# A change to a kernel

A Trainium2 kernel in Tile for eight cores. Each change is traced through the code before it is run; then its result is given, and at the end why.

## The inputs

From the reference program:

~~~python
kernel_name = 'mk_vit_tower_d1_tok_img768_r4_b78b77'
~~~

The reference program's inputs, by name, type and shape, before any split over the cores:

~~~text
x: bfloat16 [64, 12, 224, 224]
L0_tok_channel_weights: bfloat16 [12, 192]
L0_attn_Wqkv_w: bfloat16 [192, 576]
L0_attn_Wqkv_b: bfloat16 [576]
L0_attn_sel_w: bfloat16 [192, 2]
L0_attn_sel_b: bfloat16 [2]
L0_attn_out_w: bfloat16 [192, 192]
L0_attn_out_b: bfloat16 [192]
L0_attn_temperature: bfloat16 [1]
L0_ffn_in_weight: bfloat16 [768, 192]
L0_ffn_in_bias: bfloat16 [768]
L0_ffn_out_weight: bfloat16 [768, 192]
~~~

## The kernel

This version passes the check below. Parts that the changes do not touch are left out, as marked.

~~~python
import ml_dtypes
import numpy as np
import concourse.bass as bass
from concourse import mybir
from concourse.replica_groups import get_cc_xor_peer_info
BF = mybir.dt.bfloat16
F32 = mybir.dt.float32
U32 = mybir.dt.uint32
AF = mybir.ActivationFunctionType
OP = mybir.AluOpType
AX = mybir.AxisListType
PSUM = bass.MemoryType.PSUM
GROUPS = (2, 2, 2, 2)
NB = 8
E = 192
HID = 768
NT = 196
NH = 12
TOP = 14
EPS = 1e-5
NEG = -3.0e38
def input_shard_spec():
    return {"x": (("core_a", "core_b", "hbm"), None, None, None)}
class Consts:
    def __init__(self, np_dtype, rows):
        self.parts, self.at, self.width, self.np_dtype, self.rows = [], {}, 0, np_dtype, rows
    def add(self, name, a):
        a = np.asarray(a, np.float32)
        full = np.zeros((self.rows, a.shape[1]), np.float32)
        full[: a.shape[0]] = a
        self.at[name] = (self.width, a.shape)
        self.parts.append(full)
        self.width += a.shape[1]
    def load(self, nc, pool, dt, name, eng):
        arr = np.concatenate(self.parts, 1).astype(self.np_dtype)
        dram = nc.inline_tensor(arr)
        self.tile = pool.tile([self.rows, self.width], dt, name=name)
        eng.dma_start(out=self.tile[:], in_=dram[:, :])
    def __getitem__(self, name):
        o, (p, w) = self.at[name]
        return self.tile[:p, o:o + w]
def make_consts():
    bf = ml_dtypes.bfloat16
    cb = Consts(bf, 128)
    cb.add("S1", np.arange(112)[:, None] // 8 == np.arange(14)[None, :])
    ind = np.zeros((128, 14))
    for j in range(14):
        lo = j * 16 if j < 7 else 16 + (j - 7) * 16
        ind[lo:lo + 16, j] = 1
    cb.add("ind", ind)
    cb.add("mask7", np.arange(84)[:, None] // 12 == np.arange(7)[None, :])
    hm = np.arange(96)[:, None] // 16 == np.arange(6)[None, :]
    cb.add("hmq", 0.25 * hm)
    cb.add("hm12", np.concatenate([np.arange(96)[:, None] // 16 + 6 * a == np.arange(12)[None, :] for a in range(2)], 1))
    cb.add("ident", np.eye(128))
    cb.add("iota", np.tile(np.concatenate([np.arange(0, 196, 2), np.arange(1, 196, 2)])[None], (128, 1)))
    cs = Consts(bf, 13)
    cs.add("rep", np.arange(12)[:, None] == np.arange(84)[None, :] % 12)
    rh = np.zeros((13, 45))
    rl = np.zeros((13, 45))
    for c in range(12):
        rh[c, c] = rh[c, 12 + c] = 1
        rl[c, 32 + c] = 1
    rh[12, 24] = 1
    rl[12, 44] = 1
    cs.add("reph", rh)
    cs.add("repl", rl)
    p1 = np.zeros((12, 128))
    p2 = np.zeros((12, 128))
    for c in range(12):
        p1[c, 45 + c] = p1[c, 57 + c] = 1
        p2[c, c] = 1
    cs.add("place1", p1)
    cs.add("place2", p2)
    e = np.zeros((1, 128))
    e[0, 82] = 1
    cs.add("e82", e)
    e = np.zeros((1, 128))
    e[0, 12] = 1
    cs.add("e12", e)
    cs.add("ones", np.ones((8, 128)))
    cf = Consts(np.float32, 98)
    cf.add("identf", np.eye(98))
    cf.add("tok", 2 * np.arange(98)[:, None] + np.arange(2)[None, :])
    cf.add("bmask", np.eye(8))
    return cb, cs, cf
BIAS = 0.006
WARM = 8.0
FLOOR = 3300
class Stream:
    def __init__(self, gen, prio, t):
        self.gen, self.prio, self.ready = gen, prio, t
        self.want = next(gen)
class Interleave:
    LAT = 0.25
    def __init__(self, pools):
        self.engine, self.events, self.streams, self.table = {}, {}, [], None
        self.free = {k: [(0.0, i) for i in range(n)] for k, n in pools.items()}
        self.released, self.signalled, self.now = [], [], 0.0
        self.streamed, self.filler = [], None
    def spawn(self, gen, prio):
        self.streams.append(Stream(gen, prio, self.now))
    def release(self, pool, idx):
        self.released.append((pool, idx))
    def signal(self, ev):
        self.signalled.append(ev)
    def start(self, s):
# ... lines 108 to 114 left out
        if "acq" in o:
            if not self.free[o["acq"]]:
                return None
            t = max(t, min(self.free[o["acq"]])[0])
        if eng:
            t = max(t, self.engine.get(eng, 0.0))
        tab = o.get("tab")
        if tab and tab != self.table:
            t += 1.3
        return t
    def keep_warm(self, until):
        t, n = self.engine.get("PE", 1.5), 0
        while True:
            seen = sum(c for a, c in self.streamed if a > t - 3.4)
            gap = until - t
            if t < WARM:
                if gap < 0.45:
                    break
                d = 0.43
            else:
                if gap < 0.3 and seen > FLOOR:
                    break
                d = 0.265
            if seen > 4600 and t >= WARM:
                t += 0.1
            else:
                n += 1
                self.streamed.append((t, 512))
                t += d
        if n:
            self.engine["PE"] = t
            slots = [x for x in self.free["b"] if x[0] <= t]
            if slots:
                self.filler(min(slots)[1], n)
        return max(t, until)
    def run(self):
        while self.streams:
            best = None
            for s in self.streams:
                t = self.start(s)
# ... lines 155 to 184 left out
class Pass(float):
    cols = 0
def pe(n, cols, rows=128):
    t = Pass(n * max(0.0265, cols / 1950.0 + 0.0025))
    t.cols = n * cols * rows / 128.0
    return t
def dve(cols, n=1):
    return n * (0.07 + cols / 960.0)
def act(cols, n=1):
    return n * (0.055 + cols / 1200.0)
def pool_(cols, n=1):
    return n * (0.12 + cols / 600.0)
def kernel(tc, ins, outs):
# ... lines 198 to 202 left out
    V, A, G, T = nc.vector, nc.scalar, nc.gpsimd, nc.tensor
    pid = nc.sync.partition_id()
    cb, cs, cf = make_consts()
    NG = len(GROUPS)
    bases = [sum(GROUPS[:i]) for i in range(NG)]
    XB = 4
    with tc.sbuf_pool(name="x", bufs=1) as xp, tc.sbuf_pool(name="w", bufs=1) as wp, \
            tc.tile_pool(name="ps", bufs=1, space=PSUM) as pp:
        def bank(i, shape, dt=F32):
            return pp.tile(shape, dt, name=f"b{i}")
        spare = wp.tile([128, 640], BF, name="spare")
# ... lines 214 to 216 left out
        def load_x(m):
            xt.append(xp.tile([112, 12, 448], BF, name=f"x{m % XB}"))
            nc.sync.dma_start(out=xt[m][:], in_=xv[:, m * 12:(m + 1) * 12, :])
        load_x(0)
        cw = wp.tile([12, E], BF, name="cw")
# ... lines 222 to 225 left out
        selw = wp.tile([96, 2, 2], BF, name="selw")
        G.dma_start(out=selw[:], in_=selw_d.rearrange("(a p) t -> p a t", p=96))
        sc_b = wp.tile([128, 3], BF, name="sc_b")
        G.dma_start(out=sc_b[:, 0:2], in_=selb_d.rearrange("(o t) -> o t", o=1).broadcast_to([128, 2]))
        G.dma_start(out=sc_b[:, 2:3], in_=temp_d.rearrange("(o t) -> o t", o=1).broadcast_to([128, 1]))
        wqkv = wp.tile([96, 2, 576], BF, name="wqkv")
        w1 = wp.tile([128, 6, E], BF, name="w1")
        w2 = wp.tile([128, 6, E], BF, name="w2")
        wo = wp.tile([96, 2, E], BF, name="wo")
        nc.scalar.dma_start(out=w1[:], in_=w1_d.rearrange("(p a) f -> p a f", p=128))
        nc.scalar.dma_start(out=wqkv[:], in_=wqkv_d.rearrange("(a p) f -> p a f", p=96))
        nc.scalar.dma_start(out=w2[:], in_=w2_d.rearrange("(p a) f -> p a f", p=128))
        nc.scalar.dma_start(out=wo[:], in_=wo_d.rearrange("(a p) f -> p a f", p=96))
        b1 = wp.tile([128, 6], BF, name="b1")
        G.dma_start(out=b1[:], in_=b1_d.rearrange("(p a) -> p a", p=128))
        bqkv = wp.tile([96, 6], BF, name="bqkv")
        G.dma_start(out=bqkv[:], in_=bqkv_d.rearrange("(a p) -> p a", p=96))
        bo = wp.tile([1, E], BF, name="bo")
        G.dma_start(out=bo[:], in_=bo_d.rearrange("(o t) -> o t", o=1))
        for m in range(1, XB):
            load_x(m)
        h1s, Es, TTs, TCs, bds, CTs, lnTs, Us = [], [], [], [], [], [], [], {}
        for i in range(2):
            t = wp.tile([128, 2, 4, 128], BF, name=f"h1_{i}")
            G.memset(t[:, :, :, 84:128], 0.0)
            h1s.append(t)
        mhalf = wp.tile([128, 8], F32, name="mhalf")
        G.memset(mhalf[:], -0.5)
        for i, n in enumerate(GROUPS):
            t = wp.tile([84, n * 392 + 64], BF, name=f"E_{i}")
            G.memset(t[:, n * 392:], 0.0)
            Es.append(t)
            t = wp.tile([98, n, 2, 128], BF, name=f"TT_{i}")
            G.memset(t[:, :, :, 24:32], 0.0)
# ... lines 260 to 264 left out
            t = wp.tile([98, n, 2, 4, 32], BF, name=f"TC_{i}")
            V.memset(t[:, :, :, :, 12:32], 0.0)
            V.memset(t[:, :, :, :, 12:13], 1.0)
            TCs.append(t)
            t = wp.tile([128, 3, n, 32], BF, name=f"CT_{i}")
            V.memset(t[:], 0.0)
            CTs.append(t)
            t = wp.tile([97, 2, n * 32], BF, name=f"lnT_{i}")
            V.memset(t[96:97, :, :], 1.0)
            lnTs.append(t)
            bds.append(wp.tile([n, n, 32], BF, name=f"bd_{i}"))
            for m0 in range(0, n, 2):
                t = wp.tile([128, min(2, n - m0), 12, TOP], BF, name=f"U_{i}_{m0}")
                V.memset(t[:], 0.0)
                Us[i, m0] = t
        rv = wp.tile([98, 8, NB, 2 * E], BF, name="rv")
        og = rv[:, 0].rearrange("p m (k e) -> p m k e", k=2)
        ov = out.rearrange("b (p k) e -> p b (k e)", k=2)
        il = Interleave({"b": 6, "po": 1, "h1": 2, "gd": 2})
        def filler(i, n):
            t = bank(i, [128, 512])
            for _ in range(n):
                T.matmul(out=t[:], lhsT=spare[:, 0:128], rhs=spare[:, 128:640], start=True, stop=True)
        il.filler = filler
        W = {}
        def channel_weights():
            cwm = wp.tile([12, 2], F32, name="cwm")
            yield "DVE", 1.0, dict(at=5.0)
            V.tensor_reduce(out=cwm[:, 0:1], in_=cw[:], axis=AX.X, op=OP.add)
            V.tensor_scalar(out=cwm[:, 1:2], in0=cwm[:, 0:1], scalar1=1.0 / E, scalar2=None, op0=OP.mult)
            cwcf = wp.tile([12, E], F32, name="cwcf")
            V.tensor_scalar(out=cwcf[:], in0=cw[:], scalar1=cwm[:, 1:2], scalar2=None, op0=OP.subtract)
            cwc = wp.tile([12, E], BF, name="cwc")
            V.tensor_copy(out=cwc[:], in_=cwcf[:])
            i = yield "PE", 0.2, dict(acq="b")
            pt = bank(i, [96, 2, 12])
            for a in range(2):
                T.transpose(out=pt[:, a, :], in_=cwcf[:, a * 96:(a + 1) * 96], identity=cf["identf"][:12, :12])
            yield "DVE", 0.8, dict(at=7.0)
            cTf = wp.tile([96, 2, 12], F32, name="cTf")
            V.tensor_copy(out=cTf[:], in_=pt[:])
            cT = wp.tile([96, 2, 2, 12], BF, name="cT")
            V.tensor_copy(out=cT[:, :, 0, :], in_=cTf[:])
            V.tensor_tensor(out=cT[:, :, 1, :], in0=cTf[:], in1=cT[:, :, 0, :], op=OP.subtract)
            dsel = wp.tile([96, 2], F32, name="dsel")
            V.tensor_tensor(out=dsel[:], in0=selw[:, :, 1], in1=selw[:, :, 0], op=OP.subtract)
            il.release("b", i)
            W.update(cwc=cwc, cT=cT)
            il.signal("cT")
            i = yield "PE", 0.4, dict(acq="b")
            pq = bank(i, [12, 16])
            for a in range(2):
                T.matmul(out=pq[:, 0:12], lhsT=cTf[:, a, :], rhs=cTf[:, a, :], start=a == 0, stop=a == 1)
            for a in range(2):
                T.matmul(out=pq[:, 12:13], lhsT=cTf[:, a, :], rhs=dsel[:, a:a + 1], start=a == 0, stop=a == 1)
            yield "DVE", 0.8, {}
            mq = wp.tile([12, 13], F32, name="mq")
            V.tensor_scalar(out=mq[:, 0:12], in0=pq[:, 0:12], scalar1=1.0 / E, scalar2=None, op0=OP.mult)
            V.tensor_copy(out=mq[:, 12:13], in_=pq[:, 12:13])
            w3s = wp.tile([12, 50], BF, name="w3s")
            V.memset(w3s[:, 25:37], 0.0)
            V.tensor_copy(out=w3s[:, 0:12], in_=cb["ident"][0:12, 0:12])
            V.tensor_copy(out=w3s[:, 12:25], in_=mq[:])
            V.tensor_tensor(out=w3s[:, 37:50], in0=mq[:], in1=w3s[:, 12:25], op=OP.subtract)
            il.release("b", i)
            i = yield "PE", 0.1, dict(acq="b")
            p3 = bank(i, [84, 50])
            T.matmul(out=p3[:], lhsT=cs["rep"], rhs=w3s[:], start=True, stop=True)
            yield "DVE", 0.6, {}
            w3 = wp.tile([84, 50], BF, name="w3")
            V.tensor_copy(out=w3[:], in_=p3[:])
            sc = wp.tile([128, 3], F32, name="sc")
            V.tensor_copy(out=sc[:, 2:3], in_=sc_b[:, 2:3])
            V.reciprocal(out=sc[:, 0:1], in_=sc[:, 2:3])
            V.tensor_tensor(out=sc[:, 2:3], in0=sc_b[:, 1:2], in1=sc_b[:, 0:1], op=OP.subtract)
            V.tensor_tensor(out=sc[:, 1:2], in0=sc[:, 2:3], in1=sc[:, 0:1], op=OP.mult)
            il.release("b", i)
            W.update(w3=w3, sc=sc)
            il.signal("w3")
        def setup():
            EX = wp.tile([128, 4, 6, TOP], BF, name="EX")
            W["EX"] = EX
            yield "Pool", 2.5, dict(at=6.0)
            G.tensor_scalar(out=EX[:], in0=cb["ident"].rearrange("p (m s) -> p m s", m=4)[:, :, :TOP].unsqueeze(2).to_broadcast([128, 4, 6, TOP]),
                            scalar1=-100.0, scalar2=None, op0=OP.mult)
            for i, n in enumerate(GROUPS):
                G.tensor_scalar(out=bds[i][:], in0=cf["bmask"][:n, :n].unsqueeze(2).to_broadcast([n, n, 32]), scalar1=-1.0, scalar2=None, op0=OP.mult)
            il.signal("EX")
        def ffn_weights():
            cTp = wp.tile([97, 2, 128], BF, name="cTp")
            w1b = wp.tile([128, 6, 97], BF, name="w1b")
            w1t = wp.tile([97, 2, HID], BF, name="w1t")
            wf1 = wp.tile([128, HID], BF, name="wf1")
            wres = wp.tile([128, 193], BF, name="wres")
            W.update(w1t=w1t, wf1=wf1, wres=wres)
            yield "DVE", 0.7, dict(need=["cT"], at=9.0)
            V.memset(cTp[:], 0.0)
            V.memset(cTp[96:97, 1, 81:82], 1.0)
# ... lines 363 to 394 left out
        def attention_weights():
            aq = wp.tile([96, 2, 13], F32, name="aq")
            ak = wp.tile([96, 2, 12], F32, name="ak")
            av = wp.tile([96, 2, 32], BF, name="av")
            akm = wp.tile([96, 2, 6, 12], F32, name="akm")
            avm = wp.tile([96, 2, 12, 32], BF, name="avm")
            gh = wp.tile([13, 2, 144], BF, name="gh")
            gbig = wp.tile([45, 12, 45], BF, name="gbig")
            fh = wp.tile([128, 3, E], BF, name="fh")
# ... lines 404 to 449 left out
            for t in range(3):
                i = yield "PE", 0.3, dict(acq="b")
                pw = bank(i, [128, E])
                for hc in range(2):
                    T.matmul(out=pw[:], lhsT=avm[:, hc, 4 * t:4 * t + 4, :], rhs=wo[:, hc, :], start=hc == 0, stop=hc == 1 and t > 0)
                if t == 0:
                    T.matmul(out=pw[:], lhsT=cs["e12"], rhs=bo[:], start=False, stop=True)
                yield "Act", 0.3, {}
                A.copy(out=fh[:, t, :], in_=pw[:])
                il.release("b", i)
            il.signal("fh")
        def pool_image(g, m, s):
            gm = bases[g] + m
            i = yield "PE", pe(12, 14, 112), dict(acq="b", at=9.0 + 3.65 * gm if gm else 5.8)
            xm = xt[gm]
            p1 = bank(i, [128, 2, 14, 12])
            for c in range(12):
                if c and c % 3 == 0:
                    yield "PE", pe(12, 14, 112), dict(chain=True)
                for jh in range(2):
                    for r in range(2):
                        T.matmul(out=p1[:, jh, :, c], lhsT=xm[:, c, r * 224 + jh * 96:r * 224 + jh * 96 + 128],
                                 rhs=cb["S1"], start=r == 0, stop=r == 1)
            if gm + XB < NB:
                load_x(gm + XB)
            h = yield "Act", act(336), dict(acq="h1")
            hh = h1s[h]
            p1v = p1.rearrange("p a (b i) c -> p (a b) (i c)", b=2)
            A.copy(out=hh[:, 0, :, 0:84], in_=p1v)
            yield "DVE", dve(336), {}
            V.tensor_tensor(out=hh[:, 1, :, 0:84], in0=p1v, in1=hh[:, 0, :, 0:84], op=OP.subtract)
            il.release("b", i)
            if m == 0:
                s["p2i"] = yield "PE", pe(8, 7), dict(acq="b")
                s["p2"] = bank(s["p2i"], [128, s["n"], 2, 14])
                il.signal(("p2", g))
            else:
                yield "PE", pe(8, 7), dict(need=[("p2", g)])
            for ih in range(2):
                for jh in range(2):
                    for l in range(2):
                        T.matmul(out=s["p2"][:, m, ih, jh * 7:(jh + 1) * 7], lhsT=hh[:, l, jh * 2 + ih, :],
                                 rhs=cb["ind"][:, jh * 7:(jh + 1) * 7], start=l == 0, stop=l == 1)
            il.release("h1", h)
            il.signal(("pooled", g, m))
        def expand(g, s):
            n, Et = s["n"], Es[g]
            yield "Act", act(28 * n), dict(need=[("pooled", g, m) for m in range(n)])
            hi2 = wp.tile([84, n, 2, 14], BF, name=f"hi2_{g}")
            lo2 = wp.tile([84, n, 2, 14], BF, name=f"lo2_{g}")
            p2 = s["p2"]
            A.copy(out=hi2[:], in_=p2[:84])
            yield "DVE", dve(28 * n), {}
            V.tensor_tensor(out=lo2[:], in0=p2[:84], in1=hi2[:], op=OP.subtract)
            il.release("b", s["p2i"])
            Ev = Et[:, :n * 392].rearrange("p (m l i a j) -> p m l i a j", m=n, l=2, i=2, a=7)
            mk = cb["mask7"].unsqueeze(1).unsqueeze(3).to_broadcast([84, n, 7, 14])
            def half(eng, l, src, ih):
                eng.tensor_tensor(out=Ev[:, :, l, ih], in0=src[:, :, ih, :].unsqueeze(2).to_broadcast([84, n, 7, 14]), in1=mk, op=OP.mult)
            def low():
                yield "Pool", pool_(98 * n), {}
                half(G, 1, lo2, 0)
                yield "Pool", pool_(98 * n), {}
                half(G, 1, lo2, 1)
                il.signal(("Elo", g))
            il.spawn(low(), s["prio"])
            yield "DVE", dve(49 * n, 2), {}
            half(V, 0, hi2, 0)
            half(V, 0, hi2, 1)
            i = yield "PE", pe(6 * n, 25, 84), dict(acq="b", need=[("Elo", g), "w3"])
            p3 = bank(i, [128, n, 2, 25])
            w3 = W["w3"]
            for m in range(n):
                for k in range(2):
                    hi = Et[:, bass.ds(m * 392 + k, 128, step=2)]
                    lo = Et[:, bass.ds(m * 392 + 196 + k, 128, step=2)]
                    T.matmul(out=p3[:, m, k, :], lhsT=hi, rhs=w3[:, 0:25], start=True, stop=False)
                    T.matmul(out=p3[:, m, k, :], lhsT=hi, rhs=w3[:, 25:50], start=False, stop=False)
                    T.matmul(out=p3[:, m, k, :], lhsT=lo, rhs=w3[:, 0:25], start=False, stop=True)
            yield "Act", act(50 * n), {}
            pk = wp.tile([98, n, 2, 25], F32, name=f"pk_{g}")
            A.copy(out=pk[:], in_=p3[:98])
            il.release("b", i)
            yield "DVE", dve(24 * n, 2) + 0.3, {}
            pr = wp.tile([98, n, 2, 12], F32, name=f"pr_{g}")
            V.tensor_tensor(out=pr[:], in0=pk[:, :, :, 0:12], in1=pk[:, :, :, 12:24], op=OP.mult)
            stt = wp.tile([98, 9, n, 2], F32, name=f"st_{g}")
            var, ve, rstd, s1, t1, t2, rr, r2, dd = [stt[:, i] for i in range(9)]
            V.tensor_reduce(out=var, in_=pr[:], axis=AX.X, op=OP.add)
            V.tensor_scalar(out=ve, in0=var, scalar1=EPS, scalar2=None, op0=OP.add)
            yield "Pool", 0.1 + 0.41 * n, {}
            mh = mhalf[:98, :2 * n].rearrange("p (a b) -> p a b", b=2)
            G.tensor_tensor(out=rstd, in0=ve, in1=mh, op=OP.pow)
            ddT = wp.tile([98, 2, n], F32, name=f"ddT_{g}")
            s.update(pk=pk, var=var, rstd=rstd, s1=s1, t2=t2, rr=rr, r2=r2, dd=dd, mh=mh, ddT=ddT)
            il.spawn(features(g, s), s["prio"])
            yield "DVE", 0.3, {}
# ... lines 547 to 556 left out
            v16 = wp.tile([n, 16], F32, name=f"v16_{g}")
            i16 = wp.tile([n, 16], U32, name=f"i16_{g}")
            dw_ = wp.tile([n, 196], F32, name=f"dw_{g}")
            V.max(out=v16[:, 0:8], in_=pdf)
            V.match_replace(out=dw_[:], in_to_replace=v16[:, 0:8], in_values=pdf, imm_value=NEG)
            V.max_index(out=i16[:, 0:8], in_max=v16[:, 0:8], in_values=pdf)
            V.max(out=v16[:, 8:16], in_=dw_[:])
            V.max_index(out=i16[:, 8:16], in_max=v16[:, 8:16], in_values=dw_[:])
            bd = bds[g]
            V.tensor_tensor(out=bd[:, :, 0:TOP], in0=i16[:, 0:TOP].unsqueeze(1).to_broadcast([n, n, TOP]),
                            in1=cf["bmask"][:n, :n].unsqueeze(2).to_broadcast([n, n, TOP]), op=OP.mult)
            il.release("b", i)
            R = s["R"]
            i = yield "PE", 0.2, dict(acq="b", need=["EX"])
            pi = bank(i, [128, R + 1])
            T.matmul(out=pi[:, 0:R], lhsT=cs["ones"][:n, :], rhs=bd[:], start=True, stop=True)
            T.matmul(out=pi[:R, R:R + 1], lhsT=bd[:], rhs=cs["ones"][:n, 0:1], start=True, stop=True)
            yield "DVE", dve(32 * n, 2) + 0.1, {}
            S = wp.tile([98, 2, n, 32], BF, name=f"S_{g}")
            for k in range(2):
                V.tensor_scalar(out=S[:, k], in0=pi[:98, 0:R].rearrange("p (m s) -> p m s", m=n), scalar1=cf["tok"][:, k:k + 1], scalar2=None, op0=OP.is_equal)
            ic = wp.tile([R, 1], F32, name=f"ic_{g}")
            V.tensor_copy(out=ic[:], in_=pi[:R, R:R + 1])
            il.release("b", i)
            s.update(S=S, ic=ic)
            il.signal(("S", g))
            il.spawn(masks(g, s), s["prio"])
            TT = TTs[g]
            i = yield "PE", pe(2 * n, 32, 98), dict(acq="b", need=[("TT", g)])
            pt = bank(i, [128, n, 32])
            for m in range(n):
                for k in range(2):
                    T.matmul(out=pt[:, m, :], lhsT=TT[:, m, k, :], rhs=S[:, k, m, :], start=k == 0, stop=k == 1)
            il.signal(("gathered", g))
            yield "DVE", dve(32 * n), {}
            Ts = wp.tile([83, n, 32], BF, name=f"Ts_{g}")
# ... lines 593 to 603 left out
            hs = wp.tile([R, 193], F32, name=f"hs_{g}")
# ... lines 605 to 608 left out
        def features(g, s):
            n, TT, TC = s["n"], TTs[g], TCs[g]
            pk, rstd, s1, t2, var, rr, r2, dd, mh = [s[k] for k in ("pk", "rstd", "s1", "t2", "var", "rr", "r2", "dd", "mh")]
            P_ = pk[:, :, :, 0:12]
            pn = wp.tile([98, n, 2, 12], F32, name=f"pn_{g}")
# ... lines 614 to 620 left out
            def tanh():
                yield "Act", 0.1, dict(need=[("dd", g)])
                A.activation(out=dd, in_=s["ddT"].rearrange("p k n -> p n k"), func=AF.Tanh, scale=0.5)
                il.signal(("tanh", g))
# ... lines 625 to 629 left out
            G.tensor_tensor(out=f(57, 69), in0=P_, in1=f(45, 57), op=OP.subtract)
            yield "Pool", pool_(24 * n, 4), {}
            G.tensor_copy(out=f(0, 12), in_=pn[:])
            G.tensor_copy(out=f(32, 44), in_=pn[:])
            G.tensor_tensor(out=f(12, 24), in0=pn[:], in1=f(0, 12), op=OP.subtract)
            G.tensor_tensor(out=f(69, 81), in0=P_, in1=r2.unsqueeze(3).to_broadcast([98, n, 2, 12]), op=OP.mult)
            yield "Pool", 0.15 + pool_(96 * n), dict(need=[("tanh", g)])
            G.tensor_scalar(out=f(82, 83), in0=dd.unsqueeze(3), scalar1=0.5, scalar2=0.5, op0=OP.mult, op1=OP.add)
            il.signal(("TT", g))
            G.tensor_copy(out=TC.rearrange("p n k b c -> p (n k) b c")[:, :, :, 0:12],
                          in_=pn.rearrange("p n k c -> p (n k) c").unsqueeze(2).to_broadcast([98, 2 * n, 4, 12]))
        def masks(g, s):
            n, R, S, ic, TT = s["n"], s["R"], s["S"], s["ic"], TTs[g]
            io = cb["iota"][:R, :].rearrange("p (k t) -> p k t", k=2)
            kp = wp.tile([98, n, 2], F32, name=f"kp_{g}")
            mb = wp.tile([R, 2, 98], BF, name=f"mb_{g}")
            ST = wp.tile([R, 2, 98], BF, name=f"ST_{g}")
            yield "DVE", dve(64 * n) + 0.3, {}
            V.tensor_reduce(out=kp.rearrange("p n k -> p k n"), in_=S[:], axis=AX.X, op=OP.add)
            V.tensor_scalar(out=kp[:], in0=kp[:], scalar1=-1.0, scalar2=1.0, op0=OP.mult, op1=OP.add)
            V.tensor_scalar(out=mb[:], in0=io, scalar1=ic[:], scalar2=100.0, op0=OP.is_gt, op1=OP.mult)
            s.update(mb=mb, ST=ST)
            il.signal(("mb", g))
            yield "Pool", pool_(74 * n), dict(need=[("gathered", g)])
            G.tensor_tensor(out=TT[:, :, :, 45:82], in0=TT[:, :, :, 45:82], in1=kp.unsqueeze(3).to_broadcast([98, n, 2, 37]), op=OP.mult)
            i = yield "PE", pe(2 * n, 98, 98), dict(acq="b")
            pT = bank(i, [128, n, 2, 98], BF)
            for m in range(n):
                for k in range(2):
                    T.transpose(out=pT[:, m, k, :], in_=TT[:, m, k, :], identity=cb["ident"][:98, :98])
            yield "Act", act(196 * n), {}
            T2 = wp.tile([128, n, 2, 98], BF, name=f"T2_{g}")
            A.copy(out=T2[:], in_=pT[:])
            il.release("b", i)
            s["T2"] = T2
            il.signal(("T2", g))
            for m0 in range(0, n, 2):
                il.spawn(dense(g, m0, min(2, n - m0), s), s["prio"] + 50)
            yield "Pool", 0.75, {}
            G.tensor_scalar(out=ST[:], in0=io, scalar1=ic[:], scalar2=None, op0=OP.is_equal)
            il.signal(("ST", g))
        def attend(g, m0, nn, s):
            Ts, CT, TC = s["Ts"], CTs[g], TCs[g]
            i = yield "PE", pe(12, TOP * nn, 45), dict(acq="b", need=["gbig"])
            pu = bank(i, [45, nn, 12, TOP])
            for h in range(NH):
                T.matmul(out=pu[:, :, h, :], lhsT=W["gbig"][:, h, :], rhs=Ts[0:45, m0:m0 + nn, 0:TOP], start=True, stop=True)
            U = Us[g, m0]
            yield "Act", act(168 * nn), {}
            A.copy(out=U[0:45], in_=pu[:])
            yield "DVE", dve(168 * nn), {}
            V.tensor_tensor(out=U[32:45], in0=pu[32:45], in1=U[32:45], op=OP.subtract)
            il.release("b", i)
            for a in range(nn):
                il.spawn(softmax(g, m0 + a, a, U, s), s["prio"])
            i = None
            for a in range(nn):
                if a == 0:
                    i = yield "PE", pe(2, 168, 98), dict(need=[("at", g, m0 + a)], acq="b")
                    pc = bank(i, [128, nn, 168])
                else:
                    yield "PE", pe(2, 168, 98), dict(need=[("at", g, m0 + a)])
                for k in range(2):
                    T.matmul(out=pc[:, a, :], lhsT=TC[:, m0 + a, k].rearrange("p b c -> p (b c)"), rhs=s["at", m0 + a][:, k, :], start=k == 0, stop=k == 1)
            pcv = pc.rearrange("p m (t b j) -> p b m t j", t=3, b=4)
            def part(b):
                o = CT[32 * b:32 * b + 13, :, m0:m0 + nn, 0:TOP].rearrange("p t m j -> p m t j")
                if b % 2:
                    A.copy(out=o, in_=pcv[32 * b:32 * b + 13, b])
                else:
                    V.tensor_copy(out=o, in_=pcv[32 * b:32 * b + 13, b])
            yield "DVE", dve(42 * nn, 2), {}
            for b in range(4):
                part(b)
            il.engine["Act"] = il.engine.get("Act", 0.0) + act(42 * nn, 2)
            il.release("b", i)
            il.signal(("CT", g, m0))
        def softmax(g, m, a, U, s):
            R = s["R"]
            i = yield "PE", pe(4, 196, 96), dict(acq="b", need=[("mb", g), ("T2", g)])
            ps = bank(i, [84, 2, 196])
            for q in range(2):
                T.matmul(out=ps[:, q, :], lhsT=W["EX"][:R, m], rhs=s["mb"][:], start=True, stop=False)
                T.matmul(out=ps[:, q, :], lhsT=U[:, a, q * 6:(q + 1) * 6, :], rhs=s["T2"][:, m], start=False, stop=True)
            yield "DVE", dve(392), {}
            nm = wp.tile([84, 2], F32, name=f"nm_{g}_{m}")
            V.tensor_reduce(out=nm[:], in_=ps[:], axis=AX.X, op=OP.max, negate=True)
            yield "Act", act(196, 2) + 0.2, dict(tab="X")
            ex = wp.tile([84, 2, 196], BF, name=f"ex_{g}_{m}")
            sm = wp.tile([84, 2], F32, name=f"sm_{g}_{m}")
            for q in range(2):
                A.activation(out=ex[:, q, :], in_=ps[:, q, :], func=AF.Exp, bias=nm[:, q:q + 1], accum_out=sm[:, q:q + 1])
            il.release("b", i)
            yield "DVE", 0.5, {}
            V.reciprocal(out=sm[:], in_=sm[:])
            dg = wp.tile([84, 2, 84], BF, name=f"dg_{g}_{m}")
            for q in range(2):
                V.tensor_scalar(out=dg[:, q, :], in0=cb["ident"][:84, :84], scalar1=sm[:, q:q + 1], scalar2=None, op0=OP.mult)
            i = yield "PE", pe(4, 84, 84), dict(acq="b")
            pe_ = bank(i, [98, 2, 168])
            for q in range(2):
                for k in range(2):
                    T.matmul(out=pe_[:, k, q * 84:(q + 1) * 84], lhsT=ex[:, q, k * 98:(k + 1) * 98], rhs=dg[:, q, :], start=True, stop=True)
            at = wp.tile([98, 2, 168], BF, name=f"at_{g}_{m}")
            if a % 2:
                yield "Act", act(336), {}
                A.copy(out=at[:], in_=pe_[:])
            else:
                yield "DVE", dve(336), {}
                V.tensor_copy(out=at[:], in_=pe_[:])
            il.release("b", i)
            s["at", m] = at
            il.signal(("at", g, m))
        def selected(g, s):
# ... lines 744 to 751 left out
            h2 = wp.tile([R, E], F32, name=f"h2_{g}")
            V.scalar_tensor_tensor(out=h2[:], in0=pz[:], scalar=hs[:, 192:193], in1=hs[:, 0:E], op0=OP.mult, op1=OP.add)
            il.release("b", i)
            bs = wp.tile([R, 10], F32, name=f"bs_{g}")
# ... lines 756 to 761 left out
            ln = wp.tile([R, E], BF, name=f"ln_{g}")
# ... lines 763 to 770 left out
            gs = wp.tile([128, 6, R], BF, name=f"gs_{g}")
# ... lines 772 to 788 left out
            os_ = wp.tile([R, E], BF, name=f"os_{g}")
# ... lines 790 to 793 left out
        def dense(g, m0, nn, s):
            T2, base = s["T2"], s["base"]
            e = yield None, 0.0, dict(acq="gd")
            gd = wp.tile([128, 6, nn, 2, 98], BF, name=f"gd_{e}")
            def hidden(c):
                i = yield "PE", pe(1, 196 * nn), dict(acq="b", need=["wf1"])
                ph1 = bank(i, [128, nn, 2, 98])
                T.matmul(out=ph1[:], lhsT=W["wf1"][:, c * 128:(c + 1) * 128], rhs=T2[:, m0:m0 + nn], start=True, stop=True)
                yield "Act", act(196 * nn), dict(tab="G")
                A.activation(out=gd[:, c], in_=ph1[:], func=AF.Gelu)
                il.release("b", i)
                il.signal(("gd", g, m0, c))
                if c + 2 < 6:
                    il.spawn(hidden(c + 2), s["prio"] + 50)
            il.spawn(hidden(0), s["prio"] + 50)
            il.spawn(hidden(1), s["prio"] + 50)
            j = yield "PE", pe(2 * nn, 192), dict(acq="po", need=["wf1"])
            pz = [pp.tile([98, 2, E], F32, name=f"po{j}_{a}") for a in range(nn)]
            for a in range(nn):
                for k in range(2):
                    T.matmul(out=pz[a][:, k, :], lhsT=T2[:, m0 + a, k, :], rhs=W["wres"][:, 0:E], start=k == 0, stop=False)
            for c in range(6):
                yield "PE", pe(2 * nn, 192), dict(need=[("gd", g, m0, c)])
                for a in range(nn):
                    for k in range(2):
                        T.matmul(out=pz[a][:, k, :], lhsT=gd[:, c, a, k, :], rhs=w2[:, c, :], start=False, stop=False)
            il.release("gd", e)
            yield "PE", pe(2 * nn, 192) + 0.2, dict(need=[("os", g), ("ST", g)])
            for a in range(nn):
                r = slice(32 * (m0 + a), 32 * (m0 + a) + 32)
                for k in range(2):
                    T.matmul(out=pz[a][:, k, :], lhsT=s["ST"][r, k, :], rhs=s["os"][r, :], start=False, stop=k == 1)
            yield "DVE", dve(384), {}
            for a in range(nn):
                (A.copy if a % 2 else V.tensor_copy)(out=og[:, base + m0 + a], in_=pz[a][:])
            il.engine["Act"] = il.engine.get("Act", 0.0) + act(384)
            il.release("po", j)
            il.signal(("og", g, m0))
        def sender(cc, g, s):
            n = s["n"]
            yield "Pool", 1.0, dict(need=[("og", g, m0) for m0 in range(0, n, 2)])
            send(nc, tc, cc, g, s["base"], n, rv, ov, pid)
        with tc.collective(replica_groups=[list(range(8))], shared_outs=[rv[:]], sems=NG) as cc, tc.manual_schedule(engines=ENGINES):
            il.spawn(channel_weights(), 0)
            il.spawn(setup(), 5)
            il.spawn(ffn_weights(), 45)
            il.spawn(attention_weights(), 50)
            for g, n in enumerate(GROUPS):
                s = dict(n=n, base=bases[g], R=32 * n, prio=10 * (g + 1))
                for m in range(n):
                    il.spawn(pool_image(g, m, s), 10 * (g + 1) + m)
                il.spawn(expand(g, s), s["prio"])
                il.spawn(sender(cc, g, s), 0)
            il.run()
ENGINES = {mybir.EngineType.PE, mybir.EngineType.Activation, mybir.EngineType.DVE, mybir.EngineType.Pool, mybir.EngineType.SP}
def send(nc, tc, cc, i, base, n, rv, ov, pid):
    for arm in tc.SwitchCoreId([mybir.EngineType.Pool], n=256):
        rank = arm.logical % 8
        if rank == 0:
            if i == 0:
                cc.wait_entry_barrier(synchronizes=[rv[:, r] for r in range(1, 8)])
            total = 0
            for r in range(1, 8):
                info = get_cc_xor_peer_info(arm.logical + r, xor_bit=r, node_id_4=arm.node_id_4)
                total += bin(info.peer_dma_mask).count("1")
            cc.wait_inc(cc.sems[i], total, acquire=[rv[:, r, base:base + n, :] for r in range(1, 8)])
        else:
            info = get_cc_xor_peer_info(arm.logical, xor_bit=rank, node_id_4=arm.node_id_4)
            cc.remote_dma(rv[:, rank, base:base + n, :], rv[:, 0, base:base + n, :], remote_sem=cc.sems[i],
                          pid=info.peer_pid, routing_id=info.peer_routing_id, dma_engine_mask=info.peer_dma_mask)
    for r in range(8):
        nc.sync.dma_start(out=ov[:, r * NB + base:r * NB + base + n, :], in_=rv[:, r, base:base + n, :], cond=pid == 0, cond_hint=False)
~~~

## The check

Each version is built for the chip and then run in the instruction-level simulator with its race detector on. The run must end, and the outputs must be finite and agree with the reference within bounds. A version can fail by a data race, a semaphore race, a deadlock, NaN or inf, wrong values, a read of memory that it has not written, or a refusal by the build. The simulator fills memory that was never written with NaN and refuses most reads of bytes that still belong to an earlier tile. Tile gives a tile its slot at its first write; tiles of one tag take their slots in the order in which the code first writes them, while other ready work may be reordered; a deadlock over slots is found when the kernel is built. The race detector takes semaphore waits and drains, with what follows from them, as order. Queue order serves between TensorE's matmuls and transposes, except in the row-tile case below; on another engine it does not order a compute instruction's write after an earlier compute instruction's read, whatever the distance. It also counts as data races, when nothing orders them, two engines on one PSUM bank and 32-partition quadrant, reads included; two matmuls from different row tiles of one tiling mode into one bank and quadrant; and two Pool instructions in which different Q7 cores both read or both write the same 16 partitions, the cores being counted from each operand's start partition. A wait on an engine's compute instruction covers its earlier compute instructions. Most reads of SBUF or PSUM bytes last written under another tensor's name are refused, padding included.

## Change 1, to the kernel above

~~~diff
--- before.py
+++ after.py
@@ -42,7 +42,7 @@
 def make_consts():
     bf = ml_dtypes.bfloat16
     cb = Consts(bf, 128)
-    cb.add("S1", np.arange(112)[:, None] // 8 == np.arange(14)[None, :])
+    cb.add("S1", np.arange(112)[:, None] // 8 == np.arange(28)[None, :])
     ind = np.zeros((128, 14))
     for j in range(14):
         lo = j * 16 if j < 7 else 16 + (j - 7) * 16
@@ -86,7 +86,7 @@
     return cb, cs, cf
 BIAS = 0.006
 WARM = 8.0
-FLOOR = 3300
+DPRIO = 25
 class Stream:
     def __init__(self, gen, prio, t):
         self.gen, self.prio, self.ready = gen, prio, t
@@ -124,23 +124,14 @@
         return t
     def keep_warm(self, until):
         t, n = self.engine.get("PE", 1.5), 0
-        while True:
+        while until - t > 0.45:
             seen = sum(c for a, c in self.streamed if a > t - 3.4)
-            gap = until - t
-            if t < WARM:
-                if gap < 0.45:
-                    break
-                d = 0.43
-            else:
-                if gap < 0.3 and seen > FLOOR:
-                    break
-                d = 0.265
-            if seen > 4600 and t >= WARM:
+            if seen > 4600:
                 t += 0.1
             else:
                 n += 1
                 self.streamed.append((t, 512))
-                t += d
+                t += 0.43 if t < WARM else 0.265
         if n:
             self.engine["PE"] = t
             slots = [x for x in self.free["b"] if x[0] <= t]
@@ -244,7 +235,7 @@
         G.dma_start(out=bo[:], in_=bo_d.rearrange("(o t) -> o t", o=1))
         for m in range(1, XB):
             load_x(m)
-        h1s, Es, TTs, TCs, bds, CTs, lnTs, Us = [], [], [], [], [], [], [], {}
+        h1s, Es, TTs, TCs, bds, CTs, lnTs, iws, Us = [], [], [], [], [], [], [], [], {}
         for i in range(2):
             t = wp.tile([128, 2, 4, 128], BF, name=f"h1_{i}")
             G.memset(t[:, :, :, 84:128], 0.0)
@@ -273,9 +264,14 @@
             V.memset(t[96:97, :, :], 1.0)
             lnTs.append(t)
             bds.append(wp.tile([n, n, 32], BF, name=f"bd_{i}"))
+            t = wp.tile([n, 128], BF, name=f"iw_{i}")
+            V.memset(t[:], -1.0)
+            iws.append(t)
             for m0 in range(0, n, 2):
                 t = wp.tile([128, min(2, n - m0), 12, TOP], BF, name=f"U_{i}_{m0}")
                 V.memset(t[:], 0.0)
+                G.tensor_scalar(out=t[96:128], in0=cb["ident"][96:128, 96:96 + TOP].unsqueeze(1).unsqueeze(1).to_broadcast([32, min(2, n - m0), 12, TOP]),
+                                scalar1=-100.0, scalar2=None, op0=OP.mult)
                 Us[i, m0] = t
         rv = wp.tile([98, 8, NB, 2 * E], BF, name="rv")
         og = rv[:, 0].rearrange("p m (k e) -> p m k e", k=2)
@@ -342,11 +338,7 @@
             W.update(w3=w3, sc=sc)
             il.signal("w3")
         def setup():
-            EX = wp.tile([128, 4, 6, TOP], BF, name="EX")
-            W["EX"] = EX
-            yield "Pool", 2.5, dict(at=6.0)
-            G.tensor_scalar(out=EX[:], in0=cb["ident"].rearrange("p (m s) -> p m s", m=4)[:, :, :TOP].unsqueeze(2).to_broadcast([128, 4, 6, TOP]),
-                            scalar1=-100.0, scalar2=None, op0=OP.mult)
+            yield "Pool", 1.0, dict(at=6.0)
             for i, n in enumerate(GROUPS):
                 G.tensor_scalar(out=bds[i][:], in0=cf["bmask"][:n, :n].unsqueeze(2).to_broadcast([n, n, 32]), scalar1=-1.0, scalar2=None, op0=OP.mult)
             il.signal("EX")
@@ -460,21 +452,21 @@
             il.signal("fh")
         def pool_image(g, m, s):
             gm = bases[g] + m
-            i = yield "PE", pe(12, 14, 112), dict(acq="b", at=9.0 + 3.65 * gm if gm else 5.8)
+            i = yield "PE", pe(12, 28, 112), dict(acq="b", at=9.0 + 3.65 * gm if gm else 5.8)
             xm = xt[gm]
-            p1 = bank(i, [128, 2, 14, 12])
+            p1 = bank(i, [128, 3, 14, 12])
             for c in range(12):
                 if c and c % 3 == 0:
-                    yield "PE", pe(12, 14, 112), dict(chain=True)
+                    yield "PE", pe(12, 28, 112), dict(chain=True)
                 for jh in range(2):
                     for r in range(2):
-                        T.matmul(out=p1[:, jh, :, c], lhsT=xm[:, c, r * 224 + jh * 96:r * 224 + jh * 96 + 128],
+                        T.matmul(out=p1[:, jh:jh + 2].rearrange("p a i c -> p (a i) c")[:, :, c], lhsT=xm[:, c, r * 224 + jh * 96:r * 224 + jh * 96 + 128],
                                  rhs=cb["S1"], start=r == 0, stop=r == 1)
             if gm + XB < NB:
                 load_x(gm + XB)
             h = yield "Act", act(336), dict(acq="h1")
             hh = h1s[h]
-            p1v = p1.rearrange("p a (b i) c -> p (a b) (i c)", b=2)
+            p1v = p1[:, 0:2].rearrange("p a (b i) c -> p (a b) (i c)", b=2)
             A.copy(out=hh[:, 0, :, 0:84], in_=p1v)
             yield "DVE", dve(336), {}
             V.tensor_tensor(out=hh[:, 1, :, 0:84], in0=p1v, in1=hh[:, 0, :, 0:84], op=OP.subtract)
@@ -494,12 +486,11 @@
             il.signal(("pooled", g, m))
         def expand(g, s):
             n, Et = s["n"], Es[g]
-            yield "Act", act(28 * n), dict(need=[("pooled", g, m) for m in range(n)])
+            yield "DVE", dve(28 * n, 2), dict(need=[("pooled", g, m) for m in range(n)])
             hi2 = wp.tile([84, n, 2, 14], BF, name=f"hi2_{g}")
             lo2 = wp.tile([84, n, 2, 14], BF, name=f"lo2_{g}")
             p2 = s["p2"]
-            A.copy(out=hi2[:], in_=p2[:84])
-            yield "DVE", dve(28 * n), {}
+            V.tensor_copy(out=hi2[:], in_=p2[:84])
             V.tensor_tensor(out=lo2[:], in0=p2[:84], in1=hi2[:], op=OP.subtract)
             il.release("b", s["p2i"])
             Ev = Et[:, :n * 392].rearrange("p (m l i a j) -> p m l i a j", m=n, l=2, i=2, a=7)
@@ -526,11 +517,10 @@
                     T.matmul(out=p3[:, m, k, :], lhsT=hi, rhs=w3[:, 0:25], start=True, stop=False)
                     T.matmul(out=p3[:, m, k, :], lhsT=hi, rhs=w3[:, 25:50], start=False, stop=False)
                     T.matmul(out=p3[:, m, k, :], lhsT=lo, rhs=w3[:, 0:25], start=False, stop=True)
-            yield "Act", act(50 * n), {}
+            yield "DVE", dve(24 * n, 3) + 0.4, {}
             pk = wp.tile([98, n, 2, 25], F32, name=f"pk_{g}")
-            A.copy(out=pk[:], in_=p3[:98])
-            il.release("b", i)
-            yield "DVE", dve(24 * n, 2) + 0.3, {}
+            V.tensor_copy(out=pk[:], in_=p3[:98])
+            il.release("b", i)
             pr = wp.tile([98, n, 2, 12], F32, name=f"pr_{g}")
             V.tensor_tensor(out=pr[:], in0=pk[:, :, :, 0:12], in1=pk[:, :, :, 12:24], op=OP.mult)
             stt = wp.tile([98, 9, n, 2], F32, name=f"st_{g}")
@@ -565,18 +555,21 @@
             bd = bds[g]
             V.tensor_tensor(out=bd[:, :, 0:TOP], in0=i16[:, 0:TOP].unsqueeze(1).to_broadcast([n, n, TOP]),
                             in1=cf["bmask"][:n, :n].unsqueeze(2).to_broadcast([n, n, TOP]), op=OP.mult)
+            iw = iws[g]
+            V.tensor_copy(out=iw[:, 96:96 + TOP], in_=i16[:, 0:TOP])
             il.release("b", i)
             R = s["R"]
             i = yield "PE", 0.2, dict(acq="b", need=["EX"])
-            pi = bank(i, [128, R + 1])
+            pi = bank(i, [128, R + 1 + n])
+            T.matmul(out=pi[:, R + 1:R + 1 + n], lhsT=iw[:], rhs=cb["ident"][:n, :n], start=True, stop=True)
             T.matmul(out=pi[:, 0:R], lhsT=cs["ones"][:n, :], rhs=bd[:], start=True, stop=True)
             T.matmul(out=pi[:R, R:R + 1], lhsT=bd[:], rhs=cs["ones"][:n, 0:1], start=True, stop=True)
             yield "DVE", dve(32 * n, 2) + 0.1, {}
             S = wp.tile([98, 2, n, 32], BF, name=f"S_{g}")
             for k in range(2):
                 V.tensor_scalar(out=S[:, k], in0=pi[:98, 0:R].rearrange("p (m s) -> p m s", m=n), scalar1=cf["tok"][:, k:k + 1], scalar2=None, op0=OP.is_equal)
-            ic = wp.tile([R, 1], F32, name=f"ic_{g}")
-            V.tensor_copy(out=ic[:], in_=pi[:R, R:R + 1])
+            ic = wp.tile([128, 1 + n], F32, name=f"ic_{g}")
+            V.tensor_copy(out=ic[:], in_=pi[:, R:R + 1 + n])
             il.release("b", i)
             s.update(S=S, ic=ic)
             il.signal(("S", g))
@@ -636,23 +629,12 @@
             yield "Pool", 0.15 + pool_(96 * n), dict(need=[("tanh", g)])
             G.tensor_scalar(out=f(82, 83), in0=dd.unsqueeze(3), scalar1=0.5, scalar2=0.5, op0=OP.mult, op1=OP.add)
             il.signal(("TT", g))
+            il.spawn(keys(g, s), s["prio"])
             G.tensor_copy(out=TC.rearrange("p n k b c -> p (n k) b c")[:, :, :, 0:12],
                           in_=pn.rearrange("p n k c -> p (n k) c").unsqueeze(2).to_broadcast([98, 2 * n, 4, 12]))
-        def masks(g, s):
-            n, R, S, ic, TT = s["n"], s["R"], s["S"], s["ic"], TTs[g]
-            io = cb["iota"][:R, :].rearrange("p (k t) -> p k t", k=2)
-            kp = wp.tile([98, n, 2], F32, name=f"kp_{g}")
-            mb = wp.tile([R, 2, 98], BF, name=f"mb_{g}")
-            ST = wp.tile([R, 2, 98], BF, name=f"ST_{g}")
-            yield "DVE", dve(64 * n) + 0.3, {}
-            V.tensor_reduce(out=kp.rearrange("p n k -> p k n"), in_=S[:], axis=AX.X, op=OP.add)
-            V.tensor_scalar(out=kp[:], in0=kp[:], scalar1=-1.0, scalar2=1.0, op0=OP.mult, op1=OP.add)
-            V.tensor_scalar(out=mb[:], in0=io, scalar1=ic[:], scalar2=100.0, op0=OP.is_gt, op1=OP.mult)
-            s.update(mb=mb, ST=ST)
-            il.signal(("mb", g))
-            yield "Pool", pool_(74 * n), dict(need=[("gathered", g)])
-            G.tensor_tensor(out=TT[:, :, :, 45:82], in0=TT[:, :, :, 45:82], in1=kp.unsqueeze(3).to_broadcast([98, n, 2, 37]), op=OP.mult)
-            i = yield "PE", pe(2 * n, 98, 98), dict(acq="b")
+        def keys(g, s):
+            n, TT = s["n"], TTs[g]
+            i = yield "PE", pe(2 * n, 98, 98), dict(acq="b", need=[("TT", g)])
             pT = bank(i, [128, n, 2, 98], BF)
             for m in range(n):
                 for k in range(2):
@@ -664,9 +646,23 @@
             s["T2"] = T2
             il.signal(("T2", g))
             for m0 in range(0, n, 2):
-                il.spawn(dense(g, m0, min(2, n - m0), s), s["prio"] + 50)
+                il.spawn(dense(g, m0, min(2, n - m0), s), s["prio"] + DPRIO)
+        def masks(g, s):
+            n, R, S, ic = s["n"], s["R"], s["S"], s["ic"]
+            io = cb["iota"].rearrange("p (k t) -> p k t", k=2)
+            kp = wp.tile([98, 2, n], F32, name=f"kp_{g}")
+            ST = wp.tile([R, 2, 98], BF, name=f"ST_{g}")
+            yield "DVE", dve(196, n), dict(need=[("T2", g)])
+            for m in range(n):
+                V.tensor_scalar(out=s["T2"][96:128, m], in0=io[96:128], scalar1=ic[96:128, 1 + m:2 + m], scalar2=100.0, op0=OP.is_gt, op1=OP.mult)
+            s.update(ST=ST, kp=kp)
+            il.signal(("mb", g))
+            yield "DVE", dve(64 * n) + 0.1, {}
+            V.tensor_reduce(out=kp[:], in_=S[:], axis=AX.X, op=OP.add)
+            V.tensor_scalar(out=kp[:], in0=kp[:], scalar1=-1.0, scalar2=1.0, op0=OP.mult, op1=OP.add)
+            il.signal(("kp", g))
             yield "Pool", 0.75, {}
-            G.tensor_scalar(out=ST[:], in0=io, scalar1=ic[:], scalar2=None, op0=OP.is_equal)
+            G.tensor_scalar(out=ST[:], in0=io[:R], scalar1=ic[:R, 0:1], scalar2=None, op0=OP.is_equal)
             il.signal(("ST", g))
         def attend(g, m0, nn, s):
             Ts, CT, TC = s["Ts"], CTs[g], TCs[g]
@@ -706,11 +702,10 @@
             il.signal(("CT", g, m0))
         def softmax(g, m, a, U, s):
             R = s["R"]
-            i = yield "PE", pe(4, 196, 96), dict(acq="b", need=[("mb", g), ("T2", g)])
+            i = yield "PE", pe(2, 196), dict(acq="b", need=[("mb", g), ("T2", g)])
             ps = bank(i, [84, 2, 196])
             for q in range(2):
-                T.matmul(out=ps[:, q, :], lhsT=W["EX"][:R, m], rhs=s["mb"][:], start=True, stop=False)
-                T.matmul(out=ps[:, q, :], lhsT=U[:, a, q * 6:(q + 1) * 6, :], rhs=s["T2"][:, m], start=False, stop=True)
+                T.matmul(out=ps[:, q, :], lhsT=U[:, a, q * 6:(q + 1) * 6, :], rhs=s["T2"][:, m], start=True, stop=True)
             yield "DVE", dve(392), {}
             nm = wp.tile([84, 2], F32, name=f"nm_{g}_{m}")
             V.tensor_reduce(out=nm[:], in_=ps[:], axis=AX.X, op=OP.max, negate=True)
@@ -804,9 +799,9 @@
                 il.release("b", i)
                 il.signal(("gd", g, m0, c))
                 if c + 2 < 6:
-                    il.spawn(hidden(c + 2), s["prio"] + 50)
-            il.spawn(hidden(0), s["prio"] + 50)
-            il.spawn(hidden(1), s["prio"] + 50)
+                    il.spawn(hidden(c + 2), s["prio"] + DPRIO)
+            il.spawn(hidden(0), s["prio"] + DPRIO)
+            il.spawn(hidden(1), s["prio"] + DPRIO)
             j = yield "PE", pe(2 * nn, 192), dict(acq="po", need=["wf1"])
             pz = [pp.tile([98, 2, E], F32, name=f"po{j}_{a}") for a in range(nn)]
             for a in range(nn):
@@ -818,20 +813,28 @@
                     for k in range(2):
                         T.matmul(out=pz[a][:, k, :], lhsT=gd[:, c, a, k, :], rhs=w2[:, c, :], start=False, stop=False)
             il.release("gd", e)
-            yield "PE", pe(2 * nn, 192) + 0.2, dict(need=[("os", g), ("ST", g)])
+            od = wp.tile([98, nn, 2, E], BF, name=f"od_{g}_{m0}")
+            yield "Act", act(192, nn), dict(need=[("kp", g)])
+            kp = s["kp"]
             for a in range(nn):
+                A.activation(out=od[:, a, 0, :], in_=pz[a][:, 0, :], func=AF.Copy, scale=kp[:, 0, m0 + a:m0 + a + 1])
+                V.tensor_scalar(out=od[:, a, 1, :], in0=pz[a][:, 1, :], scalar1=kp[:, 1, m0 + a:m0 + a + 1], scalar2=None, op0=OP.mult)
+            il.engine["DVE"] = il.engine.get("DVE", 0.0) + dve(192, nn)
+            il.release("po", j)
+            il.signal(("od", g, m0))
+            for a in range(nn):
+                i = yield "PE", pe(2, 192, 32) + 0.2, dict(need=[("os", g), ("ST", g)], acq="b")
+                pm = bank(i, [98, 2, E])
                 r = slice(32 * (m0 + a), 32 * (m0 + a) + 32)
                 for k in range(2):
-                    T.matmul(out=pz[a][:, k, :], lhsT=s["ST"][r, k, :], rhs=s["os"][r, :], start=False, stop=k == 1)
-            yield "DVE", dve(384), {}
-            for a in range(nn):
-                (A.copy if a % 2 else V.tensor_copy)(out=og[:, base + m0 + a], in_=pz[a][:])
-            il.engine["Act"] = il.engine.get("Act", 0.0) + act(384)
-            il.release("po", j)
-            il.signal(("og", g, m0))
+                    T.matmul(out=pm[:, k, :], lhsT=s["ST"][r, k, :], rhs=s["os"][r, :], start=True, stop=True)
+                yield "DVE", dve(384), {}
+                V.tensor_tensor(out=og[:, base + m0 + a], in0=pm[:], in1=od[:, a], op=OP.add)
+                il.release("b", i)
+                il.signal(("og", g, m0 + a))
         def sender(cc, g, s):
             n = s["n"]
-            yield "Pool", 1.0, dict(need=[("og", g, m0) for m0 in range(0, n, 2)])
+            yield "Pool", 1.0, dict(need=[("og", g, m) for m in range(n)])
             send(nc, tc, cc, g, s["base"], n, rv, ov, pid)
         with tc.collective(replica_groups=[list(range(8))], shared_outs=[rv[:]], sems=NG) as cc, tc.manual_schedule(engines=ENGINES):
             il.spawn(channel_weights(), 0)
~~~

### Trace

1. The hunks in order:
 - `S1` widens from 14 to 28 columns; `DPRIO` replaces `FLOOR`; `keep_warm` is simplified.
 - New `iw_{i}` `[n,128]` BF, filled with -1 on VectorE. A Pool write fills `U[96:128]`. `EX` goes.
 - `p1` becomes `[128,3,14,12]`, with 28-column outputs.
 - `hi2` and `pk` copies move from ScalarE to VectorE.
 - `iw[:, 96:110]` takes the indices. `pi` becomes `[128, R+1+n]` with a third matmul, and `ic` becomes `[128, 1+n]`.
 - `keys` is split from `masks`. The mask goes into `T2[96:128]`; `kp` becomes `[98,2,n]`.
 - `softmax` loses its `EX` matmul.
 - `dense` gains `od_{g}_{m0}`, takes bank `pm` for the `os` part, and signals `("og", g, m)` per image; `sender` waits for these.

2. `S1`. Rows 0..111 give `row // 8` = 0..13, so columns 14..27 are zero. The tile `p1` holds 3*14*12 = 504 fp32 = 2016 bytes, inside a 2048-byte bank. For c=0, jh=0 the output covers blocks 0 and 1 (28 columns, step 12), with zeros in block 1. Then jh=1, r=0 with `start=True` overwrites blocks 1 and 2, and r=1 adds. Does that second `start=True` damage block 0? It clears bits and not data, as the Trainium skill's PSUM page states, and block 0 already has both of its r terms. For c=6 and c=11 the columns are others, so nothing is added twice. `p1[:, 0:2]` is then read in full. Closed.

3. `keep_warm`. Only filler counts change. The loop raises t on each branch, so it ends at `until - t <= 0.45`. The filler writes a whole free bank `[128, 512]` under that bank's name. Closed.

4. `U[96:128]`. `cb["ident"][96:128, 96:110]` has a one at (96+s, 96+s), so U gets -100 in row 96+s, slot s, and zero in rows 110..127. Shapes are `[32,2,12,14]` on both sides. The VectorE memset of the same tile comes first, and Tile tracks that write-after-write. Later `A.copy(out=U[0:45])` leaves rows 96+ alone.

5. A suspicion on the same line: its operands start at partition 96, so Q7 cores 0 and 1 serve 96..127, while `G.memset(t[:, :, :, 24:32])` on `TT_{i}` (98 partitions from 0) has core 6 write 96 and 97. Under the check's rule, different cores writing one 16-partition block count as a race if unordered. The printed tile dependencies do not connect U with the next group's `TT`. Whether Tile adds an order for this rule is not shown. This stays open as a possible race.

6. `hi2` and `pk` on VectorE. `lo2` now follows `hi2` on one engine, a read-after-write that Tile tracks through the tile. One PSUM input per instruction remains. Closed.

7. `iw`. Its bytes are all written by the memset, then columns 96..109 by `V.tensor_copy` from U32. Indices up to 195 are exact in BF. `T.matmul(out=pi[:, R+1:R+1+n], lhsT=iw[:], rhs=cb["ident"][:n, :n])` contracts over n=2 partitions and writes 128 partitions by 2 columns. Values are right: row 96+s, column m holds index s of image m.

8. Who writes `pi`? Every group has n=2, so R=64 and `pi` is `[128, 67]`.
 - First matmul: columns 65 and 66, partitions 0..127.
 - Second: `pi[:, 0:R]`, columns 0..63, partitions 0..127.
 - Third: `pi[:R, R:R+1]`, column 64, partitions 0..63; its `lhsT=bd[:]` has 2*32 = 64 columns, so no more rows come out.
 Column 64 on partitions 64..127 is written by none of them.

9. Who reads it? `ic = wp.tile([128, 1 + n], F32, ...)` and `V.tensor_copy(out=ic[:], in_=pi[:, R:R + 1 + n])` read columns 64..66 on all 128 partitions. That includes column 64 on partitions 64..127. Before the change the read was `pi[:R, R:R+1]`, which matched the write. Could a `start=True` fill the gap? The PSUM page says that only bits are cleared; unwritten bytes keep old data. Could the third matmul reach partitions 64+? M=64 fills quadrants 0 and 1 exactly. The bytes belong to whatever earlier `b{i}` tile wrote that bank, for instance a `p1` or a filler on 128 partitions, or were never written. The read is refused in either case.

10. Does it matter that the values go unused? `ST` reads `ic[:R, 0:1]` and the masks read `ic[96:128, 1+m]`, so partitions 64..127 of column 0 of `ic` have no consumer. The refusal is on the read itself, so this does not close it. Every group executes it, on every schedule.

11. Remaining places. `masks` uses `io[96:128]`, `ic[96:128]` and `T2[96:128]`, all in quadrant 3, after `need=[("T2", g)]`. `mb` is signalled after the mask, and `softmax` waits for both. `dense` also reads all of T2; Tile orders that against the mask write. Rows 96+ of `wf1` come from the partly left out `ffn_weights`.

12. `dense`. ScalarE reads `pz[a][:, 0]` and VectorE `pz[a][:, 1]` in one bank; the two are accesses of one tensor, which Tile serializes by bank. No matmul on `pz` has `stop=True` now, but the PSUM page gives `last_mm` no effect and allows a synchronised mid-group read. `po` is released after `kp`, which needs only `T2` and `S`, so no cycle shows. `pm` takes a bank only once `os` and `ST` are signalled. `sender` waits on `("og", g, m)` for m=0,1, and both are signalled.

13. Weighing. Step 9 is certain in every group: the first `ic` copy reads 64 partitions of a PSUM column that this tile never wrote. The Pool core overlap of step 5 would come earlier in time but is only possible, as its ordering is not visible. The expected first failure is a read of bytes never written or still holding an earlier tile's data, at `V.tensor_copy(out=ic[:], in_=pi[:, R:R + 1 + n])`.

Verdict before the run: it reads memory that it has not written, or goes out of bounds (chance of passing: 4 in 100).

### Result

The version read memory that it had not written, or went out of bounds.

~~~text
concourse.bass_interp.WorkerFailure: Worker process crashed during simulation: 1 (exit code 1), 2 (exit code 1), 3 (exit code 1), 4 (exit code 1), 5 (exit code 1), 6 (exit code 1), 7 (exit code 1), 8 (exit code 1)
Worker 1 raised RuntimeError: Attempt to read data for psum tensor b0_735 (id: 30) accessed memory that's potentially conflicting with
- b0_565 (line 203, id: 18)
(The other workers' errors are in this exception's `raised`, and on stderr.)
~~~

## Trying a fix

Step 9 found it. `b0_735` (id 30) is likely `pi`, and `b0_565` (`line 203`, id 18) the earlier tile of bank 0 whose bytes remain in column 64, partitions 64 to 127. The copy into `ic` must take only written bytes; no consumer needs the gap.

~~~diff
--- before.py
+++ after.py
@@ -570,5 +570,6 @@
                 V.tensor_scalar(out=S[:, k], in0=pi[:98, 0:R].rearrange("p (m s) -> p m s", m=n), scalar1=cf["tok"][:, k:k + 1], scalar2=None, op0=OP.is_equal)
             ic = wp.tile([128, 1 + n], F32, name=f"ic_{g}")
-            V.tensor_copy(out=ic[:], in_=pi[:, R:R + 1 + n])
+            V.tensor_copy(out=ic[:R, 0:1], in_=pi[:R, R:R + 1])
+            V.tensor_copy(out=ic[:, 1:1 + n], in_=pi[:, R + 1:R + 1 + n])
             il.release("b", i)
             s.update(S=S, ic=ic)
~~~

Both copies now read exactly what the third and the first matmul wrote. The printed consumers read `ic[:R, 0:1]` and `ic[96:128, 1 + m]`, both written. No tile or bank is added. What remains is what the crash may have hidden: the Pool write of `U[96:128]` from step 5, whose cores 0 and 1 meet core 6 of the `TT` memset, and left-out weight rows. The first of these weighs most. Chance of passing: 72 in 100.

The patched version stopped with an error in the simulator.

~~~text
concourse.bass_interp.WorkerFailure: Worker process crashed during simulation: 1 (exit code 1), 2 (exit code 1), 3 (exit code 1), 4 (exit code 1), 5 (exit code 1), 6 (exit code 1), 7 (exit code 1), 8 (exit code 1)
Worker 1 raised RuntimeError: Attempt to read from psum tensor po0_0_922 but that data is in the middle of an accumulation group.
(The other workers' errors are in this exception's `raised`, and on stderr.)
~~~

### A second try, on top of the first

The first try held: the refusal over bank 0 is gone, and a fault it hid now shows. `po0_0_922` is a `pz` tile, name `po{j}_{a}` with j=0 and a=0. Its group opens in the `wres` matmuls with `start=k == 0`. The twelve `w2` matmuls per tile, six c times two k, all pass `stop=False`. The old closing matmul, the `os` one with `stop=k == 1`, was moved by change 1 into `pm`, so nothing closes `pz` before `A.activation` and `V.tensor_scalar` read it. Step 12 rested on the chip, where `last_mm` has no effect; the simulator refuses such a read. The last `w2` matmul, c=5 and k=1, is now the last write of each tile and must carry the stop, as the `os` matmul did. No other printed group is read unclosed.

~~~diff
--- before.py
+++ after.py
@@ -813,5 +813,5 @@
                 for a in range(nn):
                     for k in range(2):
-                        T.matmul(out=pz[a][:, k, :], lhsT=gd[:, c, a, k, :], rhs=w2[:, c, :], start=False, stop=False)
+                        T.matmul(out=pz[a][:, k, :], lhsT=gd[:, c, a, k, :], rhs=w2[:, c, :], start=False, stop=c == 5 and k == 1)
             il.release("gd", e)
             od = wp.tile([98, nn, 2, E], BF, name=f"od_{g}_{m0}")
~~~

The stop falls on the last of the 14 matmuls into each `pz` tile, the same k as in the passing kernel, so both halves should be readable. No value, tile or wait changes. A Pool core race at `U[96:128]` was reported by neither run; the later risk is wrong values if left-out weight rows meet the mask rows of `T2`. Both runs stopped before the end, so that is not excluded. Chance of passing: 77 in 100.

The patched version passed the check.

The pass confirms that both refusals are gone; only the two patches together ran to the end, and no chip ran them. On printed code the patch only quiets the check: the skipped words of `ic` feed no printed consumer, and the stop flag has no observable effect on trn2. It adds one VectorE instruction per group and gives up no part of the change. The first try says that cores 0 and 1 meet core 6 of the `TT` memset; that memset ends at partition 97, so only core 0 (96 to 111) does. The worry about weight rows rested on left-out lines; the values passed.

## Why change 1 failed

Two rules decide the case, both from the check's simulator. A PSUM read may take no byte that still belongs to an earlier tile, used later or not. Before the change the read was `pi[:R, R:R+1]`, equal to the write.

The second rule is that a read of an accumulation group written as the one on `pz` here is refused until a matmul with `stop=True` has closed it. The old `os` matmuls on `pz`, with `stop=k == 1`, gave that close before the copies to `og`.

On a chip the old copy would move stale words into `ic[64:128, 0:1]`. The consumers take only `ic[:R, 0:1]` and `ic[96:128, 1 + m:2 + m]`, so by the code only the checker objects (not run). For the missing stop, the Trainium skill's PSUM page gives `last_mm` no observable effect and allows a synchronised read in mid-group.

The trace in hindsight. Steps 8 to 10 decided the first failure; the counts in them hold. Of step 9's two cases, the message shows the earlier-tile one; it names that tile `b0_565`, but not which call of `bank` made it.

Step 12 saw that no matmul on `pz` has `stop=True`, but passed it with the chip's rule. The second run shows that the simulator refuses that read, so the step missed a second failure which the first had hidden.

Step 3 is false in "Only filler counts change": the new loop also changes t, which `keep_warm` returns in `max(t, until)`, so the issue order may move.

Step 5's Pool doubt is on lines that the patched version keeps, and its pass reports no race there; what orders the two writes is not shown. The two-engine reads of `pz` in step 12 are kept too; Tile serializes them by bank, as that step says. Step 11 left the `wf1` rows to left-out lines.

To carry over. When a copy out of PSUM is widened to take in a new matmul's columns, compare its partition range column by column with each matmul's output rows, even for values that nothing uses later. When a group's last matmul moves to another tile, give its `stop=True` to the one that is now last.
